# A change to a kernel

A Trainium2 kernel in raw Bass. Each change is traced through the code before it is run; then its result is given, and at the end why.

## The inputs

The reference program's inputs, by name, type and shape:

~~~text
x: float32 [3125, 128]
src: int32 [103125]
dst: int32 [103125]
edge_attr_16: float32 [103125, 16]
edge_weight: float32 [103125]
L0_gnn_W_enc: float32 [128, 128]
L0_gnn_b_enc: float32 [128]
L0_gnn_bn_gamma: float32 [128]
L0_gnn_bn_beta: float32 [128]
L0_gnn_bn_mean: float32 [128]
L0_gnn_bn_var: float32 [128]
L0_gnn_W1: float32 [128, 128]
L0_gnn_b1: float32 [128]
L0_gnn_W2: float32 [128, 128]
L0_gnn_b2: float32 [128]
L1_gnn_W_neigh: float32 [128, 128]
L1_gnn_W_self: float32 [128, 128]
L1_gnn_b_self: float32 [128]
L2_gnn_weights: float32 [5, 128, 128]
L2_gnn_biases: float32 [5, 128]
L2_gnn_edge_ws: float32 [5, 128, 16]
L2_gnn_edge_bs: float32 [5, 128]
L3_gnn_W: float32 [128, 128]
L3_gnn_edge_w: float32 [16, 128]
L3_gnn_b: float32 [128]
~~~

## The kernel

This version passes the check below. Parts that the changes do not touch are left out, as marked.

~~~python
from contextlib import ExitStack
import concourse.bass as bass
from concourse import mybir
import numpy as np
F32 = mybir.dt.float32
BF16 = mybir.dt.bfloat16
FP8 = mybir.dt.float8e4
I32 = mybir.dt.int32
ALU = mybir.AluOpType
ACT = mybir.ActivationFunctionType
AX = mybir.AxisListType
P = 128
N = 3125
NT = -(-N // P)
NP = NT * P
NLAST = N - (NT - 1) * P
E = 103125
EC = E // P
ET = EC + 1
ELAST = E - P * EC
EK = 16
EPS = 1e-5
SLOTS = 64
ROWS = E // SLOTS + 2
PAIRS = (NT + 1) // 2
COLS = PAIRS * P
CB = 8
CA_WEIGHT = 2
CG = 16
CLAST = -(-NLAST // (2 * CG)) * 2 * CG
NGRP = ((PAIRS - 1) * P + CLAST) // CG
NBAT = NGRP * CG // CB
U = 8
NU = -(-ET // U)
ELU = E - (NU - 1) * U * P
WIN = 76
UB = 15
USTEP = 31
WOFF = 22
CH = 4
CHUNKS = [(c, min(CH, NT - c)) for c in range(0, NT, CH)]
GROUPS = [slice(a, b) for a, b in ((0, 1), (1, 3), (3, 7), (7, 13), (13, 19), (19, NT))]
NSG = len(GROUPS)
PK = EK + 2
GT = 5
NG = NT // GT
DUMP = NP
LN_STAGES = (2, 3, 8)
NONE, WEIGHT, ATTR, PROD = range(4)
def quick_constants():
    c = np.zeros((P, 4 * P + 1 + 2 * NT), np.float32)
    c[:, 0:P] = np.eye(P)
    c[:, P:2 * P] = 1.0
    c[:, 2 * P:3 * P] = np.arange(P)[None, :]
    c[:, 3 * P:4 * P] = np.triu(np.ones((P, P)), 1)
    c[:, 4 * P] = np.arange(P)
    c[:, 4 * P + 1:] = -5.0
    c[0:SLOTS, 4 * P + 1:4 * P + 1 + NT] = np.arange(NT)
    c[SLOTS:, 4 * P + 1 + NT:] = np.arange(NT)
    base = np.zeros((1, NU * U), np.float32)
    base[0] = np.repeat(USTEP * np.arange(NU) - WOFF, U)
    return {"c_quick": c, "c_base": base}
def dense_items():
    out = []
    for st, who in (("enc", "act"), ("gcn1", "act"), ("gcn2", "dve"), ("self", "dve")):
        out += [(st, c, w, who) for c, w in CHUNKS]
    out += [("neigh", 2 * q, min(2, NT - 2 * q), "dve") for q in range(PAIRS)]
    for l in range(5):
        out += [(f"edge{l}", c, w, "act" if l < 4 else "dve") for c, w in CHUNKS]
    out += [("last", c, w, "act") for c, w in CHUNKS]
    return out
def quick_program(nc, a, out, verdict, sems):
    with ExitStack() as ctx:
        def sb(name, shape, dt=F32):
            return ctx.enter_context(nc.sbuf_tensor("quick_" + name, shape, dt))
        def sem(name):
            return sems.enter_context(nc.semaphore("quick_" + name))
# ... lines 78 to 80 left out
        ident, ones, iota, below = (const[:, i * P:(i + 1) * P] for i in range(4))
        A8 = sb("A8", [P, NT, NP], FP8)
        X = sb("X", [P, NT, P])
        T = sb("T", [P, NT, P])
        T3 = sb("T3", [P, NT, 3, P], BF16)
        PTc = sb("PTc", [P, 2, CH * P])
        W = sb("W", [P, 11, P])
        WEDGE = sb("WEDGE", [EK + 3, 5, P])
# ... lines 89 to 110 left out
        RAW = work[:, 0:2 * NT * P].bitcast(I32).rearrange("p (j s) -> p j s", j=NT)
        RAW_W = work[:, 0:2 * NT * P].rearrange("p (j s) -> p j s", j=NT)[:, :, 2 * SLOTS:4 * SLOTS]
# ... lines 113 to 115 left out
        WRAW = big[:, 3800:4056].rearrange("p (b f) -> p b f", b=2)
        EWR = big[:, 4056:4136].rearrange("p (l k) -> p l k", l=5)
# ... lines 118 to 141 left out
        bias = big[0:1, 11800:11800 + 4 * P].rearrange("p (r f) -> p r f", r=4)
# ... lines 143 to 146 left out
        AW = big[:, :].rearrange("p (b j c) -> p b j c", b=4, j=NT)
        T3B = big[:, NP:NP + 3 * NT * P // 2].bitcast(BF16).rearrange("p (j k f) -> p j k f", j=NT, k=3)
        AUG = big[0:EK + 3, 0:NP]
# ... lines 150 to 152 left out
        G = big[:, 2 * NP:2 * NP + 3 * U * P].rearrange("p (b t f) -> p b t f", b=3, t=U)
        EWB = big[:, 3 * NP:3 * NP + U * P].rearrange("p (t f) -> p t f", t=U)
# ... lines 155 to 157 left out
        ps = ctx.enter_context(nc.psum_tensor("quick_ps", [P, 8, 512], F32))
        psb = ps[:, :, :].rearrange("p b c -> p (b c)").bitcast(BF16).rearrange("p (b c) -> p b c", b=8)
        rows_d = nc.dram_tensor("quick_rows", [ROWS, 4 * SLOTS], I32).ap()
        low_d = nc.dram_tensor("quick_low", [1, NU * U * P], BF16).ap()
        roots_d = nc.dram_tensor("quick_roots", [3, NP], F32).ap()
        table_d = nc.dram_tensor("quick_table", [NP, P], F32).ap()
        wlist_d = nc.dram_tensor("quick_wlist", [P, 5, COLS], BF16).ap()
        loaded = sem("loaded")
# ... lines 166 to 168 left out
        pos_in = sem("pos_in")
        dst_in = sem("dst_in")
        pos_ready = sem("pos_ready")
        pos_turned = sem("pos_turned")
        turned_taken = sem("turned_taken")
        hist_ready = sem("hist_ready")
        hist_used = sem("hist_used")
        row_counted = sem("row_counted")
        ptr_ready = sem("ptr_ready")
        ptr_go = sem("ptr_go")
        w_turned = sem("w_turned")
        root_asked = sem("root_asked")
        root_done = sem("root_done")
        dve_done = sem("dve_done")
        rows_ready = sem("rows_ready")
        lists_in = sem("lists_in")
        flat_ready = sem("flat_ready")
        turn_ready = sem("turn_ready")
        turn_taken = sem("turn_taken")
# ... lines 188 to 218 left out
        z_free_act = sem("z_free_act")
# ... lines 220 to 250 left out
        items = dense_items()
        NI = len(items)
        first_item, item_count, place = {}, {}, []
# ... lines 254 to 258 left out
        def z_taken(k):
            who = items[k][3]
            return {"act": z_free_act, "dve": z_free_dve}[who], sum(i[3] == who for i in items[:k + 1])
        def before(k):
            return max((i for i in range(k) if slot[i] == slot[k]), default=None)
        STAGES = list(first_item)
        SPLITS = ["gcn1", "gcn2", "edge0"]
        SOURCE = {"gcn1": "enc", "gcn2": "gcn1", "edge0": "neigh"}
        def p_bank(k):
            return ps[:, slot[k], :]
        def z_bank(k):
            return ps[:, 2 + slot[k], :]
        def parts_of(st):
            return T3B if st in ("edge1", "edge3") else T3
        def columns(k):
            _, c, w, _ = items[k]
            return w * P if c + w < NT else (w - 1) * P + NLAST
        def chunk_base(l):
            return 3 * NSG + (l - 1) * len(CHUNKS)
        def tiles_done_act(st):
            return sum(item_count[s] for s in STAGES[:STAGES.index(st) + 1] if items[first_item[s]][3] == "act")
        LOADED = [0]
        block = ctx.enter_context(nc.Block())
        @block.sync
        def _(sp):
            def load(dst, src, arrived=loaded):
                LOADED[0] += arrived is loaded
                return sp.dma_start(dst, src).then_inc(arrived, 16)
            load(const[:, :], a["c_quick"], pos_in)
            load(base[:, :], a["c_base"].broadcast_to([P, NU * U]), pos_in)
# ... lines 289 to 334 left out
            def low_load(u, r):
                sp.dma_start(low_in[:, r, :], low_d[0:1, bass.ds(u * (U * P), U * P)].broadcast_to([P, U * P])
                             ).then_inc(low_got[r], 16)
# ... lines 338 to 351 left out
            sp.dma_start(roots_d[2:3, :].rearrange("o (j p) -> p (o j)", p=P), deg[:, DIS2, :],
                         allow_slow_non_contiguous=True).then_inc(row_in, 16)
            sp.wait_ge(p_ready, first_item["gcn2"] + item_count["gcn2"])
            sp.dma_start(wlists[:, :, :], wlist_d[:, :, :]).then_inc(wl_in, 16)
            sp.wait_ge(p_ready, first_item["neigh"] + item_count["neigh"])
            sp.wait_ge(row_in, 32)
            sp.dma_start(AUG[EK + 1:EK + 3, :], roots_d[1:3, :]).then_inc(aug_rows, 16)
            sp.dma_start(b3_row, a["L3_gnn_b"].rearrange("(o d) -> o d", o=1).broadcast_to([P, P])).then_inc(aug_rows, 16)
            ea_d = a["edge_attr_16"]
            def unit(u, r, taken):
                sp.wait_ge(ea_taken, taken)
                sp.dma_start(ea_u[:, r, :, :], ea_d[bass.ds(u * (U * P), U * P), :].rearrange(
                    "(p t) k -> p t k", p=P)).then_inc(ea_in[r], 16)
            def all_units(base):
                with sp.Fori(0, NU // 3) as i:
                    for r in range(3):
                        unit(i * 3 + r, r, i * 3 + (r + 1 + base))
                unit(NU - 2, 0, NU - 2 + 1 + base)
                sp.wait_ge(ea_taken, NU + base)
                first, full = (NU - 1) * U * P, ELU // U
                sp.dma_start(ea_u[0:full, 1, :, :], ea_d[first:first + full * U, :].rearrange(
                    "(p t) k -> p t k", t=U)).then_inc(ea_in[1], 16)
                sp.dma_start(ea_u[full:full + 1, 1, 0:ELU - full * U, :], ea_d[first + full * U:E, :].rearrange(
                    "(p t) k -> p t k", p=1)).then_inc(ea_in[1], 16)
# ... lines 376 to 391 left out
        def wide(ap, n):
            return ap.unsqueeze(2).broadcast_to([ap.shape[0], ap.shape[1], n])
        def windows():
            step, over = USTEP * UB, WIN - USTEP
            copies, adds = [], []
            for b in range(-(-NU // UB)):
                lo = over if b else WOFF
                hi = min(step + over, NP - (step * b - WOFF))
                copies.append((b, lo, hi, step * b - WOFF + lo))
                if b:
                    adds.append((b, 0, over, step * b - WOFF))
            return copies, adds
        @block.gpsimd
        def _(pool):
            def gather(r, out_of, table, arrived):
                pool.sem_inc(scr, 1)
                for t in range(U):
                    pool.indirect_dma_start(out=out_of(r, t), out_offset=None, in_=table[:, :],
                                            in_offset=bass.IndirectOffsetOnAxis(ap=idx[:, r, t:t + 1], axis=0)
                                            ).then_inc(arrived[r], 16)
            pool.wait_ge(rows_ready, 1)
            pool.wait_ge(table_in, 8 * 16)
            for j in range(NT):
                pool.indirect_dma_start(out=RAW[:, j, :], out_offset=None, in_=rows_d[:, :],
                                        in_offset=bass.IndirectOffsetOnAxis(ap=row_i[:, 1, j:j + 1], axis=0)
                                        ).then_inc(lists_in, 16)
            pool.wait_ge(xw_out, 16 * item_count["last"])
            def rows_of(r, k):
                pool.wait_ge(gathered_used, k)
                pool.wait_ge(idx_ready, k)
                gather(r, lambda r, t: G[:, r, t, :], table_d, rows_got)
# ... lines 423 to 428 left out
        def _(v):
            n = [0]
            def link(ins, wait=True):
                n[0] += 1
                ins.then_inc(dve_done, 1)
                if wait:
                    v.wait_ge(dve_done, n[0])
# ... lines 436 to 456 left out
            def units_of(ap, half):
                return ap.rearrange("p (u t) -> p t u", t=U)[:, 4 * half:4 * half + 4, :]
            def turned(a_i, half):
                return ps[:, 4 + 2 * a_i + half, :].rearrange("p (t u) -> p t u", t=4)[:, :, 0:NU]
# ... lines 461 to 465 left out
            v.sem_inc(turned_taken, 1)
            def window_of(to, u):
                return tt(to, iota[:, 0:WIN].unsqueeze(1).broadcast_to([P, U, WIN]),
                          wide(rel_e[:, bass.ds(u * U, U)], WIN), ALU.is_equal)
            def hist_unit(u, r, k):
                v.wait_ge(hist_used, k)
                window_of(hist_hot[:, r, :, :], u).then_inc(hist_ready, 1)
# ... lines 473 to 489 left out
            link(v.tensor_reduce(flags[:, 0:1], not_less[:, :], AX.X, ALU.max), False)
            v.wait_ge(loaded, LOADED[0] * 16)
            link(v.tensor_copy(iota_b[:, :], iota), False)
            link(v.tensor_copy(ident_b[:, :], ident))
# ... lines 494 to 525 left out
            v.wait_ge(root_done, 1)
            link(v.tensor_copy(deg[:, SQ, :], root[:, 1, 0:NT]), False)
            link(v.reciprocal(deg[:, DIS, :], root[:, 1, 0:NT]), False)
            link(v.reciprocal(bn[:, 0, :], root_bn[:, 1, :]))
            link(tt(bn[:, 1, :], bn[:, 0, :], rows[:, 0, :], ALU.mult))
            link(tt(bn[:, 2, :], bn[:, 1, :], rows[:, 2, :], ALU.mult))
            link(tt(bn[:, 2, :], rows[:, 1, :], bn[:, 2, :], ALU.subtract))
            v.sem_inc(rows_ready, 1)
            v.sem_inc(sq_out, 1)
            v.wait_ge(z_free_act, tiles_done_act("enc"))
            link(tt(T[:, :, :], T[:, :, :], bn[:, 1:2, :].broadcast_to([P, NT, P]), ALU.mult))
            link(tt(T[:, :, :], T[:, :, :], bn[:, 2:3, :].broadcast_to([P, NT, P]), ALU.add))
            link(tt(T[:, :, :], T[:, :, :], wide(deg[:, DIS, :], P), ALU.mult))
            v.sem_inc(x_ready, 1)
            spread = iota.unsqueeze(1).broadcast_to([P, NT, P])
            link(tt(M1, spread, wide(offs[:, 4, :], P), ALU.is_ge), False)
            link(tt(M2, spread, wide(offs[:, 5, :], P), ALU.is_lt))
            link(tt(M1, M1, M2, ALU.mult))
            v.wait_ge(lists_in, NT * 16)
# ... lines 545 to 562 left out
            def low_hot(b, m, lists, n_c):
                return tt(hot_low[:, b, 0:n_c * P].rearrange("p (c l) -> p c l", c=n_c),
                          iota_b[:, :].unsqueeze(1).broadcast_to([P, n_c, P]),
                          wide(lists[:, 0, bass.ds(m, n_c)], P), ALU.is_equal)
            def high_hot(b, m, lists):
                return tt(hot_high[:, b, 0, :].rearrange("p (c j) -> p c j", c=CB),
                          iota_b[:, 0:NT].unsqueeze(1).broadcast_to([P, CB, NT]),
                          wide(lists[:, 1, bass.ds(m, CB)], NT), ALU.is_equal)
# ... lines 571 to 575 left out
            def pair_hots(b, m):
                def same(k, n):
                    return lists[:, k, bass.ds(m, CB)].unsqueeze(1).broadcast_to([P, n, CB])
                tt(hot_low[:, b, :].rearrange("p (l c) -> p l c", c=CB), iota_low8, same(0, P), ALU.is_equal)
                return tt(hot_high[:, b, 0:2, :].rearrange("p a (j c) -> p (a j) c", c=CB), iota_pair8, same(1, 2 * NT),
                          ALU.is_equal)
# ... lines 582 to 593 left out
            def split(st):
                base = SPLITS.index(st) * NSG
                def rest(g):
                    v.wait_ge(hi_ready, base + g + 1)
                    sl = GROUPS[g]
                    tt(T[:, sl, :], T[:, sl, :], T3[:, sl, 0, :], ALU.subtract).then_inc(r_ready, 1)
                def last(g):
                    v.wait_ge(mid_ready, base + g + 1)
                    sl = GROUPS[g]
                    tt(T3[:, sl, 2, :], T[:, sl, :], T3[:, sl, 1, :], ALU.subtract).then_inc(t3_ready, 1)
# ... lines 604 to 621 left out
            def low_unit(u):
                v.wait_ge(low_got[u % 4], 16 * (u // 4 + 1))
                if u > 1:
                    v.wait_ge(looked, u - 1)
                ts(hot_low[:, u % 2, :], low_in[:, u % 4, :], own_row, None, ALU.is_equal).then_inc(low_made, 1)
            def high_pair(b):
                w = min(2 * U, NU * U - 2 * U * b)
                link(tt(hot_high[:, b % 2, 0:2, :].rearrange("p a (c j) -> p (a c) j", j=NT)[:, 0:w, :],
                        iota_b[:, 0:NT].unsqueeze(1).broadcast_to([P, w, NT]),
                        wide(high_e[:, 2 * U * b:2 * U * b + w], NT), ALU.is_equal), False)
                return n[0]
            made = [0]
            def look_pair(b):
                w = min(2 * U, NU * U - 2 * U * b)
                for u in range(2 * b + 2, min(2 * b + 4, NU)):
                    low_unit(u)
                v.wait_ge(looked, min(2 * b + 2, NU))
                v.wait_ge(dve_done, made[0])
                link(tt(picked[:, 0:w, :], ps[:, 4 + b % 4, 0:w * NT].rearrange("p (c j) -> p c j", j=NT),
# ... lines 641 to 647 left out
            def stats_of(c, w):
                for i in range(w):
                    ins = v.bn_stats(stats[:, c + i, :], X[:, c + i, :])
                link(ins)
                for i in range(w):
                    ins = v.bn_aggr(mv[:, c + i, :], stats[:, c + i, :])
                link(ins, False)
            roots = [2]
            def norm(out_t):
                v.wait_ge(dve_done, n[0])
                link(ts(root[:, 0, 0:NT], mv[:, :, 1], EPS, None, ALU.add))
                v.sem_inc(root_asked, 1)
                roots[0] += 1
                v.wait_ge(root_done, roots[0])
                link(v.reciprocal(sd[:, 0, :], root[:, 1, 0:NT]))
                for j in range(NT):
                    ins = ts(out_t[:, j, :], X[:, j, :], mv[:, j, 0:1], sd[:, 0, j:j + 1], ALU.subtract, ALU.mult)
                link(ins)
            split("gcn1")
            def row_max(j):
                v.wait_ge(sums_in, j + 1)
                if j:
                    v.wait_ge(max_free, j)
                one = scratch[:, 0, :] if j == 0 else most[:, :]
                tt(most[:, :], one, scratch[:, j % 2, :], ALU.max).then_inc(max_free, 1)
# ... lines 673 to 730 left out
            def windows_of_unit(u, r):
                return window_of(hot_d[:, r, :, :], u)
            def attr_unit(u, r, k, got_n):
                v.wait_ge(ea_in[r], got_n)
                v.wait_ge(unit_used, k)
                tt(eas[:, r, :, 0:EK], ea_u[:, r, :, :], wide(dis_e[:, bass.ds(u * U, U)], EK), ALU.mult).then_inc(ea_taken, 1)
                v.tensor_copy(eas[:, r, :, EK], dis_e[:, bass.ds(u * U, U)])
                windows_of_unit(u, r).then_inc(eas_ready, 1)
# ... lines 739 to 752 left out
            def chunk_rest(l, m):
                c, w = CHUNKS[m]
                v.wait_ge(hi_ready, chunk_base(l) + m + 1)
                tt(T[:, c:c + w, :], T[:, c:c + w, :], parts_of(f"edge{l}")[:, c:c + w, 0, :], ALU.subtract).then_inc(r_ready, 1)
            def chunk_last(l, m):
                c, w = CHUNKS[m]
                v.wait_ge(mid_ready, chunk_base(l) + m + 1)
                to = parts_of(f"edge{l}")
                tt(to[:, c:c + w, 2, :], T[:, c:c + w, :], to[:, c:c + w, 1, :], ALU.subtract).then_inc(t3_ready, 1)
            for l in range(1, 5):
                for m in range(len(CHUNKS)):
# ... lines 764 to 784 left out
            def product_unit(u, r, k, k2, got_n, more=True):
                v.wait_ge(gathered_used, k)
                windows_of_unit(u, r).then_inc(hotd_ready, 1)
                v.wait_ge(rows_got[r], got_n)
                if more:
                    v.tensor_copy(idx[:, r, :], src_e[:, bass.ds((u + 3) * U, U)]).then_inc(idx_ready, 1)
                for h in range(2):
                    v.wait_ge(e_ready, k2 + h)
                    sl = G[:, r, 4 * h:4 * h + 4, :]
                    tt(sl, sl, ps[:, 7, :].rearrange("p (t f) -> p t f", t=4), ALU.mult).then_inc(msg_ready, 1)
                    if h == 0:
                        v.sem_inc(ea_taken, 1)
# ... lines 797 to 816 left out
        def _(act):
            def root_of():
                roots[0] += 1
                act.wait_ge(root_asked, roots[0])
                if roots[0] == 1:
                    act.activation(root_bn[:, 1, :], root_bn[:, 0, :], ACT.Sqrt)
                act.activation(root[:, 1, :], root[:, 0, :], ACT.Sqrt).then_inc(root_done, 1)
            def move(k):
                act.wait_ge(p_ready, k + 1)
                if before(k) is not None:
                    act.wait_ge(z_ready, before(k) + 1)
                w = items[k][2] * P
                act.copy(PTc[:, slot[k], 0:w], p_bank(k)[:, 0:w]).then_inc(pt_ready, 1)
            def take(k):
                st, c, w, _ = items[k]
                act.wait_ge(z_ready, k + 1)
                scale = {"gcn1": DISSQ}.get(st, DIS2SQ)
                if st in ("enc", "last"):
                    ins = act.activation(T[:, c:c + w, :].rearrange("p t f -> p (t f)"), z_bank(k)[:, 0:w * P],
                                         ACT.Relu if st == "enc" else ACT.Copy)
                    ins.then_inc(z_free_act, 1)
                else:
                    for i in range(w):
                        ins = act.activation(T[:, c + i, :], z_bank(k)[:, i * P:(i + 1) * P], ACT.Relu,
                                             scale=deg[:, scale, c + i:c + i + 1])
                    ins.then_inc(z_free_act, 1)
            def stage(st, extra=None):
                ks = range(first_item[st], first_item[st] + item_count[st])
                for k in ks:
                    move(k)
                    if items[k][3] == "act" and k > ks[0]:
                        take(k - 1)
                    if extra:
                        extra(k - ks[0])
                if items[ks[-1]][3] == "act":
                    take(ks[-1])
            def split(st):
# ... lines 854 to 860 left out
                else:
                    act.wait_ge(*z_taken(first_item[src_st] + item_count[src_st] - 1))
                for g in range(NSG):
                    sl = GROUPS[g]
                    act.copy(T3[:, sl, 0, :], T[:, sl, :]).then_inc(hi_ready, 1)
                    if g:
                        mid(base, g - 1)
                mid(base, NSG - 1)
            def mid(base, g):
                sl = GROUPS[g]
                act.wait_ge(r_ready, base + g + 1)
                act.copy(T3[:, sl, 1, :], T[:, sl, :]).then_inc(mid_ready, 1)
            roots = [0]
            act.sem_inc(grp_free, 2)
            root_of()
            stage("enc")
            act.wait_ge(low_row_out, 16)
            for m in range(10):
                k, half = m // 2, m % 2
                w = (8 if half == 0 else PAIRS - 8) * P
                act.wait_ge(turn_ready, m + 1)
                to = lists[:, k, half * 8 * P:half * 8 * P + w]
                act.copy(to, psb[:, 4 + m % 4, 0:w]).then_inc(turn_taken, 1)
            def from_group(g, out_a, out_b):
                for h, to in enumerate((out_a, out_b)):
                    ins = act.copy(to, ps[:, 4 + 2 * g + h, 0:CG * NT].rearrange("p (c j) -> p j c", c=CG))
                ins.then_inc(grp_free, 1)
            def minus_lows(lists, ca):
                theirs = lists[:, 0, :].rearrange("p (m c) -> p m c", c=CB)[:, :, CB - ca:CB]
                lows[0] += 1
                act.activation(minus_low[:, 0:ca * COLS // CB].rearrange("p (m c) -> p m c", c=ca), theirs, ACT.Copy,
                               scale=-1.0).then_inc(lows_ready, 1)
                act.wait_ge(lows_ready, lows[0])
            def low_hots(k, b, m, ca):
                act.wait_ge(hot_used, k + 1)
                act.wait_ge(low_ready, k + 1)
                for c in range(ca):
                    ins = act.activation(squares[:, c * P:(c + 1) * P], iota_b[:, :], ACT.Square,
                                         bias=minus_low[:, bass.ds(m * ca + c, 1)])
                ins.then_inc(squared, 1)
                act.wait_ge(squared, k + 1)
                act.activation(hot_low[:, b, (CB - ca) * P:], squares[:, 0:ca * P], ACT.Relu, bias=ones[:, 0:1],
                               scale=-1.0).then_inc(low_ready, 1)
# ... lines 904 to 906 left out
            for m in range(NBAT):
# ... lines 908 to 910 left out
                act.activation(A8[:, :, 2 * q * P:(2 * q + n_h) * P].rearrange("p j (h c) -> p h j c", h=n_h)[:, :, :, c:c + CB],
                               ps[:, 4 + m % 4, 0:CB * 2 * NT].rearrange("p (c h j) -> p h j c", c=CB, h=2)[:, 0:n_h, :, :],
                               ACT.Copy, saturate=False).then_inc(pair_free, 1)
            split("gcn1")
            def row_copies(i):
                for j in range(5 * i, min(5 * i + 5, NT)):
                    act.wait_ge(adj_ready, NT)
                    if j >= 2:
                        act.wait_ge(max_free, j - 1)
                    act.activation(scratch[:, j % 2, :], A8[:, j, :], ACT.Copy,
                                   accum_out=deg[:, DEG_OUT1, j:j + 1]).then_inc(sums_in, 1)
# ... lines 922 to 932 left out
            def sums_out(q, par, w):
                act.wait_ge(p_ready, q + (k0 + 1))
                act.wait_ge(z_ready, q + (k0 - 1))
                act.copy(PTc[:, par, 0:w * P], p_bank(k0 + par)[:, 0:w * P]).then_inc(pt_ready, 1)
            def pair_out(q, par, follow, last=False):
                n_g = CLAST // CG if last else P // CG
                for g in range(n_g):
                    if follow and g == n_g - 1:
                        sums_out(q - 1, 1 - par, 2)
                    if not (last and g == n_g - 1):
                        for b in range(2):
                            m = q * (P // CB) + (2 * g + 2 + b)
                            low_hots(m, b, m, CA_WEIGHT)
                    act.wait_ge(hot_used, q * (P // CB) + (2 * g + 2 + 2))
                    from_group(g % 2, AW[:, 2 * par, :, g * CG:(g + 1) * CG], AW[:, 2 * par + 1, :, g * CG:(g + 1) * CG])
# ... lines 948 to 958 left out
            def chunk_first(l, m):
                c, w = CHUNKS[m]
                act.wait_ge(*z_taken(first_item[f"edge{l - 1}"] + m))
                act.copy(parts_of(f"edge{l}")[:, c:c + w, 0, :], T[:, c:c + w, :]).then_inc(hi_ready, 1)
            def chunk_mid(l, m):
                c, w = CHUNKS[m]
                act.wait_ge(r_ready, chunk_base(l) + m + 1)
                act.copy(parts_of(f"edge{l}")[:, c:c + w, 1, :], T[:, c:c + w, :]).then_inc(mid_ready, 1)
            split("edge0")
            n_c = len(CHUNKS)
# ... lines 969 to 987 left out
            def turn_unit(r, k):
                act.wait_ge(et_ready, k)
                act.copy(ea_t[:, r, :], ps[:, 7, 0:P]).then_inc(et_in, 1)
            with act.Fori(0, NU // 3) as i:
                for r in range(3):
# ... lines 993 to 997 left out
        def _(pe):
# ... lines 999 to 1004 left out
            def zero_bank(b):
                return mm(ps[:, b, :], zero_b[0:1, 0:P], zero_b[0:1, :], start=True, stop=False, skip_group_check=True)
            def by_bank(unit):
                for b in range(-(-NU // UB)):
                    m = min(UB, NU - b * UB)
                    with pe.Fori(0, m // 3) as i:
                        for r in range(3):
                            unit(b, i * (3 * USTEP) + r * USTEP, r, i * 3 + (b * UB + r), i)
                    for r in range(m % 3):
                        unit(b, (m // 3 * 3 + r) * USTEP, r, b * UB + m // 3 * 3 + r, None)
# ... lines 1015 to 1021 left out
            pe.wait_ge(turned_taken, 1)
            for b in range(7):
                zero_bank(b)
            def hist_unit(b, col, r, u, _):
                pe.wait_ge(hist_ready, u + 1)
                for t in range(U):
                    ins = mm(ps[0:1, b, bass.ds(col, WIN)], ones_b[:, :], hist_hot[:, r, t, :],
                             start=False, stop=False, skip_group_check=True)
                ins.then_inc(hist_used, 1)
            by_bank(hist_unit)
            pe.wait_ge(row_counted, 1)
            for j in range(NT):
                ins = mm(ps[:, 4, j:j + 1], count_row[:, j * P:(j + 1) * P], ones[0:1, 0:1], start=True, stop=True)
            ins.then_inc(ptr_ready, 1)
            pe.wait_ge(loaded, LOADED[0] * 16)
            pe.transpose(ps[:, 5, 0:P], WRAW[:, 0, :], ident)
            pe.transpose(ps[:, 5, P:2 * P], WRAW[:, 1, :], ident)
            for l in range(5):
                ins = pe.transpose(ps[0:EK, 6 + l // 4, (l % 4) * P:(l % 4 + 1) * P], EWR[:, l, :], ident)
            ins.then_inc(w_turned, 1)
            pe.wait_ge(ptr_go, 1)
            mm(ps[:, 4, 32:32 + NT], below, deg[:, DEG_IN, :], start=True, stop=True)
            mm(ps[:, 4, 64:64 + NT], ones, deg[:, DEG_IN, :], start=True, stop=True).then_inc(ptr_ready, 1)
            def product(k):
                st, c, w, _ = items[k]
                pe.wait_ge(pt_ready, k + 1)
                if before(k) is not None:
                    pe.wait_ge(*z_taken(before(k)))
                if st == "edge0" and place[k] == 0:
                    pe.wait_ge(aug_rows, 32)
                for i in range(w):
                    to = z_bank(k)[:, i * P:(i + 1) * P]
                    rows_in = PTc[:, slot[k], i * P:(i + 1) * P]
                    nodes = slice((c + i) * P, (c + i + 1) * P)
                    wi = {"enc": 0, "gcn1": 1, "gcn2": 2, "neigh": 3, "self": 10, "last": 9}.get(st)
                    if wi is None:
                        wi = 4 + int(st[4:])
                    alone = st in ("neigh", "last")
                    ins = mm(to, rows_in, W[:, wi, :], start=True, stop=alone)
                    if st in ("enc", "self"):
                        ins = mm(to, ones[0:1, :], bias[:, 0 if st == "enc" else 3, :], start=False, stop=True)
                    elif st in ("gcn1", "gcn2"):
                        ins = mm(to, sq_row[:, nodes], bias[:, wi, :], start=False, stop=True)
                    elif not alone:
                        ins = mm(to, AUG[:, nodes], WEDGE[:, wi - 4, :], start=False, stop=True)
                ins.then_inc(z_ready, 1)
            def buffers_free(k):
                if before(k) is not None:
                    pe.wait_ge(pt_ready, before(k) + 1)
            def turn(k, src):
                _, c, w, _ = items[k]
                buffers_free(k)
                for i in range(w):
                    ins = pe.transpose(p_bank(k)[:, i * P:(i + 1) * P], src[:, c + i, :], ident)
                ins.then_inc(p_ready, 1)
            def look_up(u):
                if u == 0:
                    pe.wait_ge(table_made, 1)
                pe.wait_ge(low_made, u + 1)
                pe.wait_ge(look_taken, u // 2 + 1)
                for t in range(U):
                    at = (u % 2 * U + t) * NT
                    ins = mm(ps[:, 4 + u // 2 % 4, at:at + NT], hot_low[:, u % 2, t * P:(t + 1) * P], deg_b[:, :],
                             start=True, stop=True)
                ins.then_inc(looked, 1)
            def spread(k, looks=None, owed=None):
# ... lines 1088 to 1090 left out
                for j in range(NT):
                    if place[k] == 0 and st in SPLITS:
                        for g, tiles in enumerate(GROUPS):
                            if tiles.start == j:
                                pe.wait_ge(t3_ready, SPLITS.index(st) * NSG + g + 1)
                    elif place[k] == 0:
                        for m, (first, _) in enumerate(CHUNKS):
# ... lines 1098 to 1101 left out
                    for part in range(3):
                        ins = mm(p_bank(k)[:, 0:wide_n], parts[:, j, part, :], A8[:, j, c * P:c * P + wide_n],
                                 start=(j == 0 and part == 0), stop=(j == NT - 1 and part == 2))
                    if looks and j >= 2 and j - 2 < len(looks):
                        look_up(looks[j - 2])
                ins.then_inc(p_ready, 1)
            def stage(st, fill):
                ks = range(first_item[st], first_item[st] + item_count[st])
                for k in ks:
                    fill(k)
                    if k > ks[0]:
                        product(k - 1)
                product(ks[-1])
            stage("enc", lambda k: turn(k, X))
            for m in range(10):
                k, half = m // 2, m % 2
                if m in (0, 4):
                    pe.wait_ge(flat_ready, 1 + m // 4)
                if m >= 4:
                    pe.wait_ge(turn_taken, m - 3)
                for q in range(8 * half, min(8 * half + 8, PAIRS)):
                    ins = pe.transpose(psb[:, 4 + m % 4, (q % 8) * P:(q % 8 + 1) * P],
                                       flat[:, k, 2 * q:2 * q + 2, :].rearrange("p j s -> p (j s)"), ident_b[:, :])
# ... lines 1125 to 1140 left out
            def pair_batch(r, k):
                pe.wait_ge(pair_free, k)
                pe.wait_ge(pair_hot, k)
                low = hot_low[:, r % 2, :].rearrange("p (l c) -> p c l", c=CB)
                high = hot_high[:, r % 2, 0:2, :].rearrange("p a (j c) -> p c (a j)", c=CB)
                for c in range(CB):
                    ins = mm(ps[:, 4 + r, c * 2 * NT:(c + 1) * 2 * NT], low[:, c, :], high[:, c, :], start=True, stop=True)
                ins.then_inc(pair_used, 1)
# ... lines 1149 to 1154 left out
            def spread_and_look(k):
                c = place[k] - 1
                spread(k, range(20 * c, NU if c == 4 else 20 * c + 20) if 0 <= c < 5 else None)
# ... lines 1158 to 1161 left out
            k0 = first_item["neigh"]
            def neigh(par, w, js):
                for j in js:
                    for i in range(w):
                        ins = mm(p_bank(k0 + par)[:, i * P:(i + 1) * P], T[:, j, :], AW[:, 2 * par + i, j, :],
                                 start=False, stop=False, skip_group_check=True)
                return ins
            def neigh_start(q, par, last=False):
                pe.wait_ge(grp_free, NGRP + 2 if last else q * (P // CG) + (P // CG + 2))
                pe.wait_ge(pt_ready, q + (k0 - 1))
                zero_bank(par)
            def neigh_product(q, par, w):
                pe.wait_ge(pt_ready, q + (k0 + 1))
                pe.wait_ge(z_free_dve, q + (z_taken(k0 - 1)[1] - 1))
                for i in range(w):
                    ins = mm(z_bank(k0 + par)[:, i * P:(i + 1) * P], PTc[:, par, i * P:(i + 1) * P], W[:, 3, :],
                             start=True, stop=True)
                ins.then_inc(z_ready, 1)
# ... lines 1180 to 1202 left out
            neigh_start(PAIRS - 1, 0, last=True)
            neigh(0, w_last, range(NT)).then_inc(p_ready, 1)
            neigh_product(PAIRS - 1, 0, w_last)
            pe.wait_ge(x_ready, 3)
# ... lines 1207 to 1209 left out
            def attr_unit(b, col, r, u, _):
                pe.wait_ge(eas_ready, u + 1)
                for t in range(U):
                    ins = mm(ps[0:EK + 1, b, bass.ds(col, WIN)], eas[:, r, t, :], hot_d[:, r, t, :],
                             start=False, stop=False, skip_group_check=True)
                ins.then_inc(unit_used, 1)
# ... lines 1216 to 1228 left out
            pe.wait_ge(flag_go, 1)
            mm(ps[0:1, 4, 0:1], sd[:, 1, 0:1], ones[:, 0:1], start=True, stop=True).then_inc(flag_mm, 1)
            pe.wait_ge(flag_ready, 1)
            pe.wait_ge(*z_taken(NI - 1))
# ... lines 1233 to 1236 left out
            def product_unit(b, col, r, u, i):
                if i is None:
                    pe.wait_ge(ea_in[r], per_ring[r] + (16 * (u // 3) + 16 if u < NU - 1 else 16 * (u // 3) + 32))
                else:
                    pe.wait_ge(ea_in[r], i * 16 + (per_ring[r] + 16 + 16 * (b * UB // 3)))
                pe.wait_ge(msg_ready, u * 2 + 1)
                pe.transpose(ps[:, 7, 0:P], ea_u[:, r, :, :].rearrange("p t k -> p (t k)"), ident).then_inc(et_ready, 1)
                pe.wait_ge(et_in, u + 1)
                for h in range(2):
# ... lines 1246 to 1263 left out
def steps():
    out = [("turn", "X", "PT"), ("dense", 0)]
    for st, kind, scale, loop in ((1, NONE, "dis", True), (2, NONE, "dis", True)):
        out += [("sum", kind, scale, loop), ("turn", "AG", "PT"), ("dense", st)]
    out += [("turn", "X", "XT"), ("sum", WEIGHT, "inv", False), ("turn", "AG", "PT")]
    out += [("sum", ATTR, "dis2", False), ("turn", "AG", "AUG"), ("dense", 3)]
    for st in range(4, 9):
        out += [("sum", NONE, "dis2", True), ("turn", "AG", "PT"), ("dense", st)]
    out += [("turn", "X", "PT"), ("dense", 9), ("sum", PROD, None, False), ("final",)]
    return out
# ... lines 1274 to 1286 left out
def general_program(nc, a, out, verdict, sems):
    with ExitStack() as ctx:
        def sb(name, shape, dt=F32):
            return ctx.enter_context(nc.sbuf_tensor(name, shape, dt))
        def sem(name):
            return sems.enter_context(nc.semaphore(name))
        const = sb("const", [P, 4 * P + 1])
        ident, ones, iota, tril = (const[:, i * P:(i + 1) * P] for i in range(4))
        dump_row = const[:, 4 * P:4 * P + 1]
        sels = sb("sels", [PK, 4, P])
        X = sb("X", [P, NT, P])
        T = sb("T", [P, NT, P])
        AG = sb("AG", [P, NT, P])
        Y = sb("Y", [P, NT, P])
        PT = sb("PT", [P, NP])
        XT = sb("XT", [P, NP])
        AUG = sb("AUG", [P, NP])
        W = sb("W", [P, 11, P])
        WRAW = sb("WRAW", [P, 2, P])
        EWR = sb("EWR", [P, 5, EK])
        WEDGE = sb("WEDGE", [EK + 1, 5, P])
        bias = sb("bias", [1, 10, P])
# ... lines 1309 to 1326 left out
        before = sb("before", [P, P])
# ... lines 1328 to 1340 left out
        z = ctx.enter_context(nc.psum_tensor("z", [P, 2, 2 * 512], F32))
        ps_hist = ctx.enter_context(nc.psum_tensor("ps_hist", [P, 512], F32))
        ps_row = ctx.enter_context(nc.psum_tensor("ps_row", [P, 512], F32))
        ps_mul = ctx.enter_context(nc.psum_tensor("ps_mul", [P, 512], F32))
        ps_sum = ctx.enter_context(nc.psum_tensor("ps_sum", [P, 512], F32))
        table = nc.dram_tensor("table", [NP, P], F32).ap()
        sums = nc.dram_tensor("sums", [NP + P, P], F32).ap()
        loaded = sem("loaded")
# ... lines 1349 to 1352 left out
        z_free_act = sem("z_free_act")
# ... lines 1354 to 1389 left out
        def free_count(k):
            return sum(f == fills[k] for f in fills[:k + 1])
        z_free = {"act": z_free_act, "dve": z_free_dve}
        def tile(k, i):
            return z[:, k % 2, i * P:(i + 1) * P]
        def region(k):
            return z[:, k % 2, 0:GT * P]
# ... lines 1397 to 1406 left out
        N_LOADS = []
        def wanted(engine):
            return engine.value_load(verdict[0:1, 0:1], min_val=0, max_val=1)
        @block.sync
        def _(sp):
            with sp.If(wanted(sp) == 1):
                def load(dst, src, s=loaded):
                    sp.dma_start(dst, src).then_inc(s, 16)
                    if s is loaded:
                        N_LOADS.append(1)
# ... lines 1417 to 1442 left out
                for s in order:
                    if s[0] == "sum":
# ... lines 1445 to 1451 left out
                        if k:
                            sp.wait_ge(ag_ready, k)
                            sp.wait_ge(z_free_act, ag_turned[k - 1])
                        sp.dma_start(AG[:, :, :], sums[0:NP, :].rearrange("(j p) f -> p j f", p=P)).then_inc(summed, 16)
                        k += 1
# ... lines 1457 to 1487 left out
        TD = 12
        @block.vector
        def _(v):
            with v.If(wanted(v) == 1):
                n = [0]
                def link(ins, wait=True):
                    n[0] += 1
                    ins.then_inc(dve_done, 1)
                    if wait:
                        v.wait_ge(dve_done, n[0])
# ... lines 1498 to 1504 left out
                link(v.memset(pay_col[:, EK + 1:PK], 1.0))
                v.wait_ge(loaded, 16 * len(N_LOADS))
                link(v.tensor_copy(iota_b[:, :], iota))
                link(v.tensor_copy(dst_f[:, :], dst_i[:, :]))
# ... lines 1509 to 1545 left out
                def scale_of(name):
                    return {"dis": 2, "dis2": 3, "inv": 4}[name]
                def each_node(kind):
                    return deg[:, scale_of(kind), :].unsqueeze(2).broadcast_to([P, NT, P])
                def norm(k0, out):
                    for g in range(NG):
                        v.wait_ge(z_ready, k0 + g + 1)
                        sl = slice(g * GT, (g + 1) * GT)
                        link(v.tensor_tensor(Y[:, sl, :], region(k0 + g).rearrange("p (t f) -> p t f", t=GT),
                                             X[:, sl, :], ALU.add))
                        v.sem_inc(z_free_dve, 1)
                    norm_rows(out)
# ... lines 1558 to 1579 left out
                for s in order:
                    if s[0] == "turn":
                        z_k += NG
                    elif s[0] == "dense":
# ... lines 1584 to 1593 left out
                        else:
                            v.wait_ge(z_free_act, free_count(z_k + NG - 1))
                            if s[1] == 0:
                                link(v.tensor_tensor(T[:, :, :], T[:, :, :], bn[:, 2:3, :].broadcast_to([P, NT, P]), ALU.mult))
# ... lines 1598 to 1601 left out
                    elif s[0] == "sum":
# ... lines 1603 to 1610 left out
                        with v.Fori(0, ET) as t:
                            def done(i):
                                v.wait_ge(dve_done, t * TD + (base + i))
# ... lines 1614 to 1618 left out
                            done(4)
                            v.tensor_scalar(diag[:, :], ident, row_f[:, 0:1], None, ALU.mult).then_inc(dve_done, 1)
                            done(5)
                            v.sem_inc(cols_ready, 1)
# ... lines 1623 to 1629 left out
                            done(7)
                            v.tensor_scalar(n_before[:, :], n_before[:, :], 1.0, None, ALU.min).then_inc(dve_done, 1)
                            v.tensor_tensor(to_dump[:, :], dump_row, row_f[:, :], ALU.subtract).then_inc(dve_done, 1)
                            done(9)
# ... lines 1634 to 1660 left out
        def _(act):
            with act.If(wanted(act) == 1):
# ... lines 1663 to 1666 left out
                for s in order:
                    if s[0] == "turn":
                        to = {"PT": PT, "XT": XT, "AUG": AUG}[s[2]]
                        for g in range(NG):
                            act.wait_ge(z_ready, z_k + g + 1)
                            act.copy(to[:, g * GT * P:(g + 1) * GT * P], region(z_k + g)).then_inc(z_free_act, 1)
                        z_k += NG
                    elif s[0] == "dense":
# ... lines 1675 to 1679 left out
                        else:
# ... lines 1681 to 1683 left out
                            for g in range(NG):
                                act.wait_ge(z_ready, z_k + g + 1)
                                for i in range(GT):
                                    j = g * GT + i
                                    scale = 1.0 if st in (0, 9) else deg[:, 2 if st < 3 else 3, j:j + 1]
                                    ins = act.activation(T[:, j, :], tile(z_k + g, i), ACT.Copy if st == 9 else ACT.Relu, scale=scale)
                                ins.then_inc(z_free_act, 1)
                        z_k += NG
                    elif s[0] == "sum":
# ... lines 1693 to 1699 left out
        def _(pe):
            with pe.If(wanted(pe) == 1):
                pe.sem_inc(hot_used, 2)
                pe.wait_ge(loaded, 16 * len(N_LOADS))
                for h in range(2):
                    pe.matmul(ps_hist[:, 0:NT], zeros[:, :], zeros[:, 0:NT], start=True, stop=False, skip_group_check=True)
# ... lines 1706 to 1713 left out
                pe.transpose(z[:, 0, 0:P], WRAW[:, 0, :], ident)
                pe.transpose(z[:, 0, P:2 * P], WRAW[:, 1, :], ident).then_inc(z_ready, 1)
                for i in range(5):
                    ins = pe.transpose(z[0:EK, 1, i * P:(i + 1) * P], EWR[:, i, :], ident)
# ... lines 1718 to 1721 left out
                for s in order:
# ... lines 1723 to 1736 left out
                    elif s[0] == "dense":
                        st = s[1]
                        pe.wait_ge(z_free_act, turned)
                        if st in LN_STAGES:
                            x_n += 1
# ... lines 1742 to 1755 left out
                    elif s[0] == "sum":
                        first = k * ET
                        with pe.Fori(0, ET) as t:
                            pe.wait_ge(cols_ready, t + (first + 1))
                            pe.matmul(ps_row[:, 0:P], ones, diag[:, :], start=True, stop=True).then_inc(pe_row, 1)
                            pe.transpose(ps_mul[0:PK, 256:256 + P], pay_col[:, :], ident).then_inc(pe_pay, 1)
                            pe.wait_ge(pay_ready, t + (first + 1))
                            pe.matmul(ps_mul[:, 0:P], pay_t[:, :], sels[:, s[1], :], start=True, stop=True).then_inc(pe_mul, 1)
# ... lines 1764 to 1767 left out
def build(nc, a, out):
    with ExitStack() as sems:
        verdict = sems.enter_context(nc.sbuf_tensor("verdict", [1, 1], I32))
        quick_program(nc, a, out, verdict, sems)
        general_program(nc, a, out, verdict, sems)
def host_arrays():
    c_general, c_sel = general_constants()
    return {"c_general": c_general, "c_sel": c_sel, **quick_constants()}
_OUT = "out_0_dram"
def kernel(**inputs):
    import concourse.bacc as bacc
    from concourse.bass_utils import run_bass_kernel_spmd
    nc = bacc.Bacc("TRN2", target_bir_lowering=False, num_devices=1)
    arrays, args = {}, {}
    for name, a in {**inputs, **host_arrays()}.items():
        a = np.ascontiguousarray(a)
        arrays[f"in_{name}_dram"] = a
        args[name] = nc.dram_tensor(f"in_{name}_dram", a.shape, mybir.dt.from_np(a.dtype), kind="ExternalInput").ap()
    out = nc.dram_tensor(_OUT, (N, P), F32, kind="ExternalOutput").ap()
    build(nc, args, out)
    return run_bass_kernel_spmd(nc, [arrays], core_ids=[0]).results[0][_OUT]
~~~

## The check

Each version is built for the chip and then run in the instruction-level simulator with its race detector on. The run must end, and the outputs must be finite and agree with the reference within bounds. A version can fail by a data race, a semaphore race, a deadlock, NaN or inf, wrong values, a read of memory that it has not written, or a refusal by the build. The simulator fills memory that was never written with NaN and refuses most reads of bytes that still belong to an earlier tile.

## Change 1, to the kernel above

~~~diff
--- before.py
+++ after.py
@@ -39,6 +39,7 @@
 WOFF = 22
 CH = 4
 CHUNKS = [(c, min(CH, NT - c)) for c in range(0, NT, CH)]
+ENC_STEPS = [(c, min(2, NT - c)) for c in range(0, NT, 2)]
 GROUPS = [slice(a, b) for a, b in ((0, 1), (1, 3), (3, 7), (7, 13), (13, 19), (19, NT))]
 NSG = len(GROUPS)
 PK = EK + 2
@@ -62,7 +63,7 @@
     return {"c_quick": c, "c_base": base}
 def dense_items():
     out = []
-    for st, who in (("enc", "act"), ("gcn1", "act"), ("gcn2", "dve"), ("self", "dve")):
+    for st, who in (("gcn1", "act"), ("gcn2", "dve"), ("self", "dve")):
         out += [(st, c, w, who) for c, w in CHUNKS]
     out += [("neigh", 2 * q, min(2, NT - 2 * q), "dve") for q in range(PAIRS)]
     for l in range(5):
@@ -175,6 +176,8 @@
         hist_used = sem("hist_used")
         row_counted = sem("row_counted")
         ptr_ready = sem("ptr_ready")
+        enc_done_pe = sem("enc_done_pe")
+        enc_done_act = sem("enc_done_act")
         ptr_go = sem("ptr_go")
         w_turned = sem("w_turned")
         root_asked = sem("root_asked")
@@ -275,8 +278,6 @@
             return w * P if c + w < NT else (w - 1) * P + NLAST
         def chunk_base(l):
             return 3 * NSG + (l - 1) * len(CHUNKS)
-        def tiles_done_act(st):
-            return sum(item_count[s] for s in STAGES[:STAGES.index(st) + 1] if items[first_item[s]][3] == "act")
         LOADED = [0]
         block = ctx.enter_context(nc.Block())
         @block.sync
@@ -532,7 +533,7 @@
             link(tt(bn[:, 2, :], rows[:, 1, :], bn[:, 2, :], ALU.subtract))
             v.sem_inc(rows_ready, 1)
             v.sem_inc(sq_out, 1)
-            v.wait_ge(z_free_act, tiles_done_act("enc"))
+            v.wait_ge(enc_done_act, len(ENC_STEPS) + 1)
             link(tt(T[:, :, :], T[:, :, :], bn[:, 1:2, :].broadcast_to([P, NT, P]), ALU.mult))
             link(tt(T[:, :, :], T[:, :, :], bn[:, 2:3, :].broadcast_to([P, NT, P]), ALU.add))
             link(tt(T[:, :, :], T[:, :, :], wide(deg[:, DIS, :], P), ALU.mult))
@@ -831,10 +832,9 @@
                 st, c, w, _ = items[k]
                 act.wait_ge(z_ready, k + 1)
                 scale = {"gcn1": DISSQ}.get(st, DIS2SQ)
-                if st in ("enc", "last"):
-                    ins = act.activation(T[:, c:c + w, :].rearrange("p t f -> p (t f)"), z_bank(k)[:, 0:w * P],
-                                         ACT.Relu if st == "enc" else ACT.Copy)
-                    ins.then_inc(z_free_act, 1)
+                if st == "last":
+                    act.activation(T[:, c:c + w, :].rearrange("p t f -> p (t f)"), z_bank(k)[:, 0:w * P],
+                                   ACT.Copy).then_inc(z_free_act, 1)
                 else:
                     for i in range(w):
                         ins = act.activation(T[:, c + i, :], z_bank(k)[:, i * P:(i + 1) * P], ACT.Relu,
@@ -872,8 +872,18 @@
                 act.copy(T3[:, sl, 1, :], T[:, sl, :]).then_inc(mid_ready, 1)
             roots = [0]
             act.sem_inc(grp_free, 2)
+            n_enc = len(ENC_STEPS)
+            for m in range(n_enc + 1):
+                act.wait_ge(enc_done_pe, m + 1)
+                if m < n_enc:
+                    w = ENC_STEPS[m][1] * P
+                    ins = act.copy(PTc[:, m % 2, 0:w], ps[:, 7, 0:w])
+                if m:
+                    c, w = ENC_STEPS[m - 1]
+                    ins = act.activation(T[:, c:c + w, :].rearrange("p t f -> p (t f)"), ps[:, 7, 2 * P:(2 + w) * P],
+                                         ACT.Relu)
+                ins.then_inc(enc_done_act, 1)
             root_of()
-            stage("enc")
             act.wait_ge(low_row_out, 16)
             for m in range(10):
                 k, half = m // 2, m % 2
@@ -1028,12 +1038,29 @@
                     ins = mm(ps[0:1, b, bass.ds(col, WIN)], ones_b[:, :], hist_hot[:, r, t, :],
                              start=False, stop=False, skip_group_check=True)
                 ins.then_inc(hist_used, 1)
-            by_bank(hist_unit)
+            def enc_step(m):
+                pe.wait_ge(enc_done_act, m) if m else pe.wait_ge(loaded, LOADED[0] * 16)
+                if m < len(ENC_STEPS):
+                    c, w = ENC_STEPS[m]
+                    for i in range(w):
+                        ins = pe.transpose(ps[:, 7, i * P:(i + 1) * P], X[:, c + i, :], ident)
+                if m:
+                    for i in range(ENC_STEPS[m - 1][1]):
+                        to = ps[:, 7, (2 + i) * P:(3 + i) * P]
+                        mm(to, PTc[:, (m - 1) % 2, i * P:(i + 1) * P], W[:, 0, :], start=True, stop=False)
+                        ins = mm(to, ones[0:1, :], bias[:, 0, :], start=False, stop=True)
+                ins.then_inc(enc_done_pe, 1)
+            for u in range(NU):
+                hist_unit(u // UB, u % UB * USTEP, u % 3, u, None)
+                m, off = divmod(u - 9, 7)
+                if off == 0 and 0 <= m < len(ENC_STEPS):
+                    enc_step(m)
+            enc_step(len(ENC_STEPS))
             pe.wait_ge(row_counted, 1)
             for j in range(NT):
                 ins = mm(ps[:, 4, j:j + 1], count_row[:, j * P:(j + 1) * P], ones[0:1, 0:1], start=True, stop=True)
             ins.then_inc(ptr_ready, 1)
-            pe.wait_ge(loaded, LOADED[0] * 16)
+            pe.wait_ge(enc_done_act, len(ENC_STEPS) + 1)
             pe.transpose(ps[:, 5, 0:P], WRAW[:, 0, :], ident)
             pe.transpose(ps[:, 5, P:2 * P], WRAW[:, 1, :], ident)
             for l in range(5):
@@ -1053,13 +1080,13 @@
                     to = z_bank(k)[:, i * P:(i + 1) * P]
                     rows_in = PTc[:, slot[k], i * P:(i + 1) * P]
                     nodes = slice((c + i) * P, (c + i + 1) * P)
-                    wi = {"enc": 0, "gcn1": 1, "gcn2": 2, "neigh": 3, "self": 10, "last": 9}.get(st)
+                    wi = {"gcn1": 1, "gcn2": 2, "neigh": 3, "self": 10, "last": 9}.get(st)
                     if wi is None:
                         wi = 4 + int(st[4:])
                     alone = st in ("neigh", "last")
                     ins = mm(to, rows_in, W[:, wi, :], start=True, stop=alone)
-                    if st in ("enc", "self"):
-                        ins = mm(to, ones[0:1, :], bias[:, 0 if st == "enc" else 3, :], start=False, stop=True)
+                    if st == "self":
+                        ins = mm(to, ones[0:1, :], bias[:, 3, :], start=False, stop=True)
                     elif st in ("gcn1", "gcn2"):
                         ins = mm(to, sq_row[:, nodes], bias[:, wi, :], start=False, stop=True)
                     elif not alone:
@@ -1112,7 +1139,6 @@
                     if k > ks[0]:
                         product(k - 1)
                 product(ks[-1])
-            stage("enc", lambda k: turn(k, X))
             for m in range(10):
                 k, half = m // 2, m % 2
                 if m in (0, 4):
~~~

### Trace

1. Hunks in the diff's order.
 - `ENC_STEPS`: 13 steps `(0,2),(2,2)...(24,1)`.
 - `dense_items` drops the 7 "enc" items, so `items`, `first_item`, `place`, `slot`, `before`, `k0` and `z_taken` all shift.
 - New semaphores `enc_done_pe` and `enc_done_act`.
 - `tiles_done_act` is removed, and the DVE wait on `z_free_act` becomes `enc_done_act >= 14`.
 - `take` loses its enc branch; "last" keeps `ACT.Copy`.
 - ACT gains a 14-trip loop ahead of `root_of()`, using PSUM bank 7, `PTc` and `T`.
 - PE: the histogram `by_bank` loop becomes an unrolled loop with `enc_step` inside it; the `loaded` wait becomes `enc_done_act >= 14`.
 - `product` loses its enc cases, and the old PE `stage("enc", ...)` goes.

2. Histogram unroll. E = 103125, so EC = 805, ET = 806 and NU = 101. `by_bank` gave b = 0..6 with 15 units each and 11 in the last. For b = 6: three trips of three (u = 90..98), then r = 0, 1 for u = 99, 100. The new call is `hist_unit(u // UB, u % UB * USTEP, u % 3, u, None)`. UB is a multiple of 3, so `u % 3` equals the old r (99 % 3 = 0, 100 % 3 = 1). The largest column is 14*31 + 76 = 510, inside 512. The `hist_ready` and `hist_used` counts are unchanged.

3. When the enc steps run. `m, off = divmod(u - 9, 7)`: u = 9 gives m = 0, u = 16 gives m = 1, u = 51 gives m = 6, u = 93 gives m = 12. u = 100 gives m = 13, which is not below 13. For u < 9, m is negative; u = 2 gives off = 0 with m = -1, which `0 <= m` rejects. `enc_step(13)` follows the loop. That is fourteen steps, each exactly once.

4. Handshake.
 - PE step 0 waits `loaded`, transposes tiles 0 and 1 into bank 7 columns 0..255, and sets `enc_done_pe` to 1.
 - ACT trip 0 waits for 1, copies to `PTc[:,0]`, and sets `enc_done_act` to 1.
 - PE step 1 waits for 1, transposes tiles 2 and 3, multiplies `PTc[:,0]` into columns 256..511, and sets 2.
 - ACT trip 1 copies to `PTc[:,1]`, takes columns 256..511 into T tiles 0 and 1, and sets 2.
 - Middle, m = 6: PE waits for 6, reads `PTc[:,1]`, and sets 7; ACT trip 6 writes `PTc[:,0]`.
 - m = 12: w = 1, columns 0..127.
 - m = 13: PE waits for 13, and its one product reads `PTc[:,0]` (12 % 2), columns 256..383; ACT takes tile 24 only and sets 14.

 Do PE and ACT ever hold bank 7 together? PE step m starts after trips 0..m-1, and trip m after step m. The increment sits on the last instruction of each batch. The Trainium skill's PSUM page states that matmuls complete in program order and that the ScalarE queue is strict FIFO, so one increment covers the batch. The accesses strictly alternate.

5. `PTc` reuse. Trip m overwrites the buffer that PE step m-1 read (parity (m-2) % 2 = m % 2). Trip m waits `enc_done_pe >= m + 1`, later than that read. This closes.

6. Accumulation in bank 7. The PSUM page says that a first matmul with the start flag clears written bits over its whole bank and quadrants. Each pair is `start=True, stop=False` followed at once by `stop=True` on the same columns, so no other group opens between them. Transposes precede the pairs and need no accumulation. The histogram's open groups lie in banks 0..6, set up by `for b in range(7): zero_bank(b)`, and a clear touches only its own bank. Bank 7 was last read by DVE through `turned` (banks 4..7); PE passes `pe.wait_ge(turned_taken, 1)` first. Afterwards the fifth EWR transpose (l = 4) writes bank 7, and `pe.wait_ge(enc_done_act, len(ENC_STEPS) + 1)` precedes it. Ordered at both ends.

7. Inputs moved earlier: X, `W[:, 0]`, `bias[:, 0]`. `LOADED[0]` is final when PE code is traced, since `@block.sync` comes first. Is the zero padding of X tile 24 in place? The printed lines do not show its writer. Step 12 is issued after `hist_ready >= 94`, so any DVE setup ahead of the histogram is ordered, and a loaded padding is covered by `loaded`. The old PE enc read came after the `loaded` wait but also after `ptr_go`, so a hidden writer could have relied on the latter. Whether `W[:,0]` is loaded directly or made from `WRAW` is left out. Open, with no contradiction in sight.

8. Can the earlier `loaded` wait deadlock? It would if one counted load waited for the histogram's end. The middle of the sync code is left out. DVE makes histogram hots before its own `loaded` wait. ACT previously began at `root_of()`, and nothing printed ahead of it feeds the histogram. ACT now waits on PE only, and PE's steps need `loaded`, ACT and, through the `hist_ready` waits issued ahead of them, DVE's hots. `root_asked` is met later, after which `root_done` follows. No cycle in the printed lines.

9. DVE normalisation. `v.wait_ge(enc_done_act, 14)` comes after trip 13, which is after every T tile was written. The tiles are 2 × 12 + 1 = 25, so all of T is covered before the three `tt` passes.

10. Later counts. `z_free_act` no longer counts enc, and `z_taken` counts over the new `items`, so waits built from it shift together. `p_ready`, `pt_ready` and `z_ready` start at gcn1 = item 0; waits use `first_item` or `k0`. First gcn1 items now have `before` None: banks 0..3 were last read by DVE as histogram rows, and PE passes `row_counted`. ACT's first `move` into `PTc` follows `enc_done_pe >= 14`. Ordered.

11. Parity at neigh. k0 falls from 28 to 21. `zero_bank(par)` and `PTc[:, par]` must match `p_bank(k0 + par)`, so `slot[k0 + par]` must be par. If slot were k % 2, `slot[21]` would be 1: bank 0 zeroed while bank 1 accumulated, giving wrong values. If slot is place % 2, `slot[21]` stays 0. The definition is left out. `before(k)` searches `max(i ... if slot[i] == slot[k])`, a form needless for plain alternation by k but needed when the slot restarts per stage. That favours place. With place, self's last item has place 6, slot 0, exactly as before the change, so neigh's neighbours are unaltered.

12. Other names. `SOURCE` still maps gcn1 to "enc"; the printed `else` of ACT's split would raise a KeyError for it, but an omitted branch precedes that `else`. T for gcn1 comes from DVE after `x_ready`, so a separate branch is what gcn1 needs. Early aliases of T or `PTc` are not visible; both have their own `sb` buffers.

13. Weighing. The riskiest new access is bank 7 shared by PE and ACT during the histogram, closed by `pe.wait_ge(enc_done_act, m)` and `act.wait_ge(enc_done_pe, m + 1)`. Residual doubt is slot parity (wrong values), then the early `loaded` wait (a hang). The forecast is a pass.

Verdict before the run: it passes the check (chance of passing: 73 in 100).

### Result

The version passed the check. It also gave the right result on a Trainium2 chip.

## Why change 1 passed

A near version failed with a data race:

~~~text
PsumBankConflict: PSUM bank conflict (core 0): PE WRITE(quick_ps) and the earlier Activation READ(quick_ps) both use PSUM bank 7, partitions 0-31, and nothing orders them: the earlier instruction is Activation instruction #26 and engine PE is only synchronized with Activation instructions through #25.
Prior Instruction I-3488 : ACT Activation wait:S[quick_enc_done_pe]>=14 out=[dt.float32@quick_T_set+3072:[[3200, 128], [1, 128]]] in=[dt.float32@quick_ps_set+3840:[[4096, 128], [1, 128]], 0, 1, 0] func=ActivationFunctionType.Relu  update:S[quick_enc_done_act]++1
[cut]
~~~

From that version to this one:

~~~diff
--- before.py
+++ after.py
@@ -1061,4 +1061,5 @@
                 ins = mm(ps[:, 4, j:j + 1], count_row[:, j * P:(j + 1) * P], ones[0:1, 0:1], start=True, stop=True)
             ins.then_inc(ptr_ready, 1)
+            pe.wait_ge(enc_done_act, len(ENC_STEPS) + 1)
             pe.transpose(ps[:, 5, 0:P], WRAW[:, 0, :], ident)
             pe.transpose(ps[:, 5, P:2 * P], WRAW[:, 1, :], ident)
~~~

The riskiest place is bank 7's handover from the encoder to the weight transposes. ACT's last trip (m = 13) reads bank 7 columns 256 to 383 for tile 24. `enc_step(13)` itself waits only for `enc_done_act` 13, so once it has issued nothing orders PE after that read. The fifth `EWR` transpose (l = 4) then writes `ps[0:EK, 7, 0:P]`. The line that orders the two is `pe.wait_ge(enc_done_act, len(ENC_STEPS) + 1)`, that is, 14, ahead of the `WRAW` transposes.

The near version lacks exactly that line. Its message shows the ACT Relu waiting `quick_enc_done_pe` >= 14, reading offset 3840 (7·512 + 256) and writing `T` at 3072 (tile 24). The trips hold 1 + 12·2 + 1 = 26 activations, which fits #26 as the last and #25 as the end of trip 12. The PE write is not named by id; bank 7 and partitions 0-31 make it likely the l = 4 transpose, whose 16 rows lie in that quadrant. The columns differ, yet they conflict: the message and the PSUM page of the Trainium skill count by bank and quadrant.

Within the loop, `pe.wait_ge(enc_done_act, m)` and `act.wait_ge(enc_done_pe, m + 1)` alternate the two engines.

The trace in hindsight. The forecast was right. Step 6 decided it: it names the l = 4 transpose in bank 7 and the wait for 14 that precedes it, and the near version's failure confirms that reason; step 4 closes the alternation inside the loop. Step 13 credits only the loop waits, although the exit wait is the one shown to matter.

Step 11 guessed at the left-out slot definition. The pass settles that neigh's banks match at k0 = 21, but not how slot is defined; `pe.wait_ge(pt_ready, q + (k0 - 1))` fits alternation across the stage boundary at least as well. Steps 7, 8, 10 and 12 also leaned on left-out lines. The pass settles their doubts about the padding, `W[:, 0]`, the early `loaded` wait, bank reuse and the split branch.

To carry over. When a PE and ACT ping-pong is moved into a borrowed PSUM bank, check that the bank's next user waits for the consumer's final count, since the last producer step waits for one less. Compare by bank and quadrant, not by columns.
